# A change to a kernel

A Trainium2 kernel in raw Bass. Each change is traced through the code before it is run; then its result is given, and at the end why.

## The inputs

From the reference program:

~~~python
kernel_name = 'mk_macaron_d1_jaxref_r8_b2c473'
_drawn_inputs = setup_inputs
def setup_inputs(seed: int=0):
    np.random.seed(seed)
    _w = jnp.asarray
    def _L0_attn_setup():
        import jax, jax.numpy as jnp
        import numpy as np
        HIDDEN = 512
        HEAD_DIM = 128
        N_Q_HEADS = 32
        N_KV_HEADS = 8
        SLIDING_WINDOW = 128
        ROPE_THETA = 10000.0
        BATCH, SEQ = (1, 256)
        def _rope(t, pos):
            d = t.shape[-1]
            half = d // 2
            inv_freq = ROPE_THETA ** (-jnp.arange(half, dtype=jnp.float32) / half)
            ang = pos[:, None].astype(jnp.float32) * inv_freq[None, :]
            cos = jnp.cos(ang)[None, :, None, :]
            sin = jnp.sin(ang)[None, :, None, :]
            t1, t2 = (t[..., :half], t[..., half:])
            return jnp.concatenate([t1 * cos - t2 * sin, t1 * sin + t2 * cos], axis=-1)
        key = jax.random.key(seed)
        ks = jax.random.split(key, 5)
        w_scale = HIDDEN ** (-0.5)
        return {'x': jax.random.normal(ks[0], (BATCH, SEQ, HIDDEN), jnp.float32), 'wq': jax.random.normal(ks[1], (HIDDEN, N_Q_HEADS * HEAD_DIM), jnp.float32) * w_scale, 'wk': jax.random.normal(ks[2], (HIDDEN, N_KV_HEADS * HEAD_DIM), jnp.float32) * w_scale, 'wv': jax.random.normal(ks[3], (HIDDEN, N_KV_HEADS * HEAD_DIM), jnp.float32) * w_scale, 'wo': jax.random.normal(ks[4], (N_Q_HEADS * HEAD_DIM, HIDDEN), jnp.float32) * w_scale}
    _L0_attn_in = _L0_attn_setup()
    def _L0_ffn_setup():
        import jax, jax.numpy as jnp
        import numpy as np
        B, S, D, O, E, R = (2, 512, 512, 512, 8, 16)
        TOP_K = 2
        SCALING = 32.0 / 16.0
        key = jax.random.key(seed)
        k = jax.random.split(key, 6)
        x = jax.random.normal(k[0], (B, S, D), dtype=jnp.float32)
        W_base = jax.random.normal(k[1], (O, D), dtype=jnp.float32) * 0.02
        b_base = jax.random.normal(k[2], (O,), dtype=jnp.float32) * 0.02
        W_router = jax.random.normal(k[3], (E, D), dtype=jnp.float32) * 0.01
        lora_A = jax.random.normal(k[4], (E, R, D), dtype=jnp.float32) * (1.0 / np.sqrt(D))
        lora_B = jax.random.normal(k[5], (E, O, R), dtype=jnp.float32) * 0.02
        return {'x': x, 'W_base': W_base, 'b_base': b_base, 'W_router': W_router, 'lora_A': lora_A, 'lora_B': lora_B}
    _L0_ffn_in = _L0_ffn_setup()
    _d = {'L0_attn_x': _L0_attn_in['x'], 'L0_attn_wq': _L0_attn_in['wq'], 'L0_attn_wk': _L0_attn_in['wk'], 'L0_attn_wv': _L0_attn_in['wv'], 'L0_attn_wo': _L0_attn_in['wo'], 'L0_ffn_W_base': _L0_ffn_in['W_base'], 'L0_ffn_b_base': _L0_ffn_in['b_base'], 'L0_ffn_W_router': _L0_ffn_in['W_router'], 'L0_ffn_lora_A': _L0_ffn_in['lora_A'], 'L0_ffn_lora_B': _L0_ffn_in['lora_B']}
    _x0 = _d['L0_attn_x']
    _d['L0_attn_x'] = jax.random.normal(jax.random.fold_in(jax.random.key(seed), 1), (4, 256, 512), dtype=_x0.dtype)
    del _x0
    return _d
def setup_inputs(seed=0):
    import zlib
    import numpy as np
    out = dict(_drawn_inputs(seed))
    spreads = {}
    factors = {}
    for name, (base, spread) in spreads.items():
        noise = np.random.default_rng([zlib.crc32(name.encode()), seed]).standard_normal(out[name].shape)
        drawn = base * np.exp(spread * noise) if base else spread * noise
        out[name] = jnp.asarray(drawn.astype(out[name].dtype))
    for name, factor in factors.items():
        out[name] = (out[name] * factor).astype(out[name].dtype)
    return out
~~~

## The kernel

This version passes the check below. Parts that the changes do not touch are left out, as marked.

~~~python
from contextlib import ExitStack
import numpy as np
import concourse.bass as bass
import concourse.mybir as mybir
from concourse.alu_op_type import AluOpType as ALU
F32 = mybir.dt.float32
F32R = mybir.dt.float32r
I32 = mybir.dt.int32
ACT = mybir.ActivationFunctionType
P = 128
BATCH, SEQ, HID = 4, 256, 512
TOK = BATCH * SEQ
NT = TOK // P
KT = HID // P
HEADS, KV, DH = 32, 8, 128
G = HEADS // KV
WINDOW = 128
EXPERTS, RANK, OUT = 8, 16, 512
ER = EXPERTS * RANK
ARW = ER + EXPERTS
# ... lines 21 to 29 left out
RING = 5
# ... lines 31 to 34 left out
PASSES = ((0, 0), (0, 1), (1, 0))
assert WINDOW == P and SEQ == 2 * P and OUT == HID and G * DH == HID
def constants():
    ident = np.eye(P, dtype=np.float32)
# ... lines 39 to 50 left out
def macaron(nc, x_in, wq, wk, wv, wo, w_base, b_base, w_router, lora_a, lora_b, ident_in, mask_in, rope_in, out):
    ctx = ExitStack()
    with ctx:
        def sb(name, shape, dt=F32):
            return ctx.enter_context(nc.sbuf_tensor(name, shape, dt))
        def sem(name):
            return ctx.enter_context(nc.semaphore(name))
        x = sb("x", [P, NT, HID])
        xnT = [sb(f"xnT_{s}", [P, KT, TOK], F32R) for s in ("hi", "lo")]
        ident = sb("ident", [P, P])
        mask = sb("mask", [P, 3 * P])
        rope = sb("rope", [P, 4, SEQ])
        half_bias = sb("half_bias", [P, OUT])
        ar = [sb(f"ar_{s}", [P, KT, ARW], F32R) for s in ("hi", "lo")]
        lb = [sb(f"lb_{s}", [P, OUT], F32R) for s in ("hi", "lo")]
        raw = sb("raw", [P, RING, HID])
        wq_s = [sb(f"wq_{s}", [P, KT, G * DH], F32R) for s in ("hi", "lo")]
        wk_s = [sb(f"wk_{s}", [P, KT, DH], F32R) for s in ("hi", "lo")]
        wv_s = [sb(f"wv_{s}", [P, KT, DH], F32R) for s in ("hi", "lo")]
        wo_s = [sb(f"wo_{s}", [P, G, HID], F32R) for s in ("hi", "lo")]
        q = [sb(f"q_{s}", [P, 2, G, HALF], F32R) for s in ("hi", "lo")]
        k_both = sb("k_hi_lo", [P, 2, 2, HALF], F32R)
        k = [k_both[:, s, :, :] for s in range(2)]
        v = [sb(f"v_{s}", [P, 2, HT, DH], F32R) for s in ("hi", "lo")]
        swap = sb("swap", [P, 2, HID])
        rot = sb("rot", [P, 2, HID])
        sm = sb("sm", [P, 2, 3 * P])
        prob = sb("prob", [P, 2, 3 * P])
        pT = [sb(f"pT_{s}", [P, 3, G, P], F32R) for s in ("hi", "lo")]
        oT = [sb(f"oT_{s}", [P, 2, 2, G, P], F32R) for s in ("hi", "lo")]
# ... lines 81 to 85 left out
        stats = sb("stats", [P, NT, 6])
        mv = sb("mv", [P, NT, 2])
        var = sb("var", [P, NT])
        rstd = sb("rstd", [P, NT])
# ... lines 90 to 92 left out
        esub = sb("esub", [P, 2, 8])
        ebuf = sb("ebuf", [P, 2, 2, 16])
# ... lines 95 to 100 left out
        ones_b = prob[:, :, :].rearrange("p a c -> p (a c)")
        b_stage, ones = ones_b[0:1, 0:OUT], ones_b[0:1, OUT:OUT + P]
        wb = [q[s][:, 0, :, :] for s in range(2)]
# ... lines 104 to 110 stand in the diff
        la_landed, lbr_landed, b_landed = sem("lora_a_landed"), sem("lora_b_landed"), sem("bias_landed")
# ... lines 112 to 118 stand in the diff
        ht_done, hthi_done, htlo_done = sem("hT_done"), sem("hT_hi"), sem("hT_lo")
        out_done, x_out = sem("ffn_out_done"), sem("ffn_x_done")
        stored = sem("stored")
        raw_landed = [sem(f"raw_landed{i}") for i in range(RING)]
        conv_hi, conv_lo, wo_lo = sem("w_hi_done"), sem("w_lo_done"), sem("wo_lo_done")
        a_done, a_free = sem("proj_done"), sem("proj_bank_read")
        vcopy_done, vt_done = sem("vT_copied"), sem("v_transposed")
        swap_done, t2_done, sum_done = sem("swap_done"), sem("sin_done"), sem("rope_sum_done")
        qhi_done, qlo_done, vhi_done = sem("qk_hi"), sem("qk_lo"), sem("v_hi")
        part_done = sem("part_scores_done")
        s_done, min_done, exp_done = sem("scores_done"), sem("min_done"), sem("exp_done")
        rinv_done, norm_done = sem("rinv_done"), sem("norm_done")
        t_done, pthi_done, ptlo_done = sem("pT_done"), sem("pT_hi"), sem("pT_lo")
        pv_done, othi_done, otlo_done = sem("pv_done"), sem("oT_hi"), sem("oT_lo")
        c_done, x_added = sem("wo_done"), sem("attn_x_done")
# ... lines 134 to 157 left out
        def _(sp):
            sp.dma_start(ident[:, :], ident_in).then_inc(ident_landed, 16)
# ... lines 160 to 165 stand in the diff
                sp.dma_start(raw[:, slot, :] if len(src.shape) == 2 else
                             raw[:, slot, :].rearrange("p (t n) -> p t n", t=KT), src).then_inc(raw_landed[slot], 16)
# ... lines 168 to 171 left out
            def group(g, last):
# ... lines 173 to 175 left out
                for kind, i in order:
# ... lines 177 to 182 left out
                    elif kind == "q":
                        if i < WO_POOL:
                            sp.wait_ge(conv_lo, wo_lo_pool(g, i))
                        else:
                            sp.wait_ge(wo_lo, wo_lo_dve(g, i))
                        off, src = 5 + i, wq_src(g + 1, i)
                    else:
# ... lines 190 to 202 stand in the diff
            with sp.Fori(1, KV - 1) as g:
                group(g, False)
            group(KV - 1, True)
            sp.wait_ge(kept, 32)
            sp.wait_ge(s_done, SLOTS * (2 * KV - 1))
# ... lines 208 to 210 left out
            for t in range(NT):
                sp.wait_ge(x_out, NT + t + 1)
                sp.dma_start(ov[:, t, :], x[:, t, :]).then_inc(stored, 16)
            sp.wait_ge(stored, 16 * NT)
        @block.gpsimd
        def _(pool):
# ... lines 217 to 229 stand in the diff
                if len(hi.shape) == 3:
                    src = src.rearrange("p (t n) -> p t n", t=KT)
                nc.gpsimd.tensor_tensor(lo, src, hi.bitcast(F32), ALU.subtract).then_inc(conv_lo, 1)
# ... lines 233 to 238 left out
            def rope_sum(j, m):
                r = 5 * j + m
                pool.wait_ge(t2_done, r + 1)
                pool.wait_ge(a_free, 6 * j + m + 1)
                nc.gpsimd.tensor_tensor(rot[:, m % 2, :], rot[:, m % 2, :], swap[:, m % 2, :],
                                        ALU.add).then_inc(sum_done, 1)
            def rope_lo(j, m, par):
                r = 5 * j + m
                hi = k[0][:, par, :] if m == 0 else q[0][:, par, m - 1, :]
                lo = k[1][:, par, :] if m == 0 else q[1][:, par, m - 1, :]
                pool.wait_ge(qhi_done, r + 1)
                nc.gpsimd.tensor_tensor(lo, rot[:, m % 2, :], hi.bitcast(F32), ALU.subtract).then_inc(qlo_done, 1)
            def weights(g, hf, s, last):
# ... lines 252 to 256 left out
                if hf == 0 and s == 7 and not last:
                    for i in range(KT):
                        split_lo(wq_pos(g + 1, i), (6 + 5 + i) % RING, wq_s[0][:, i, :], wq_s[1][:, i, :])
                if hf == 1 and s == 2 and not last:
                    split_lo(wv_pos(g + 1), (6 + 9) % RING, wv_s[0][:, :, :], wv_s[1][:, :, :])
            def group(g, last):
# ... lines 263 to 337 stand in the diff
                if len(dst.shape) == 3:
                    src = src.rearrange("p (t n) -> p t n", t=KT)
                nc.scalar.activation(dst, src, ACT.Copy).then_inc(conv_hi, 1)
# ... lines 341 to 365 left out
            def rope_hi(j, m, par):
                r = 5 * j + m
                hi = k[0][:, par, :] if m == 0 else q[0][:, par, m - 1, :]
                act.wait_ge(sum_done, r + 1)
                wait(act, s_done, SLOTS * (j - 1))
                nc.scalar.activation(hi, rot[:, m % 2, :], ACT.Copy).then_inc(qhi_done, 1)
# ... lines 372 to 380 left out
            def softmax_exp(u, s):
                act.wait_ge(min_done, u + 1)
                wait(act, t_done, u - 1)
                for i, (lo, hi) in enumerate(((0, P), (P, 3 * P))):
                    last = nc.scalar.activation(prob[:, s % 2, lo:hi], sm[:, s % 2, lo:hi], ACT.Exp,
                                                bias=nmax[:, s % 2, i:i + 1], scale=-1.0,
# ... lines 387 to 393 left out
            def o_hi(beta, par):
                for i in range(2):
                    act.wait_ge(pv_done, 2 * beta + i + 1)
                    wait(act, c_done, 2 * (beta - 1))
                    nc.scalar.activation(oT[0][:, par, i, :, :], O[i][:, :].rearrange("p (h n) -> p h n", h=G),
                                         ACT.Copy).then_inc(othi_done, 1)
            def group(g, first, last):
                for hf in range(2):
                    for s in range(SLOTS):
                        u, beta, b = 16 * g + 8 * hf + s, 4 * g + 2 * hf + s // G, s // G
                        start = first and hf == 0
# ... lines 405 to 414 stand in the diff
                            rope_swap(2 * g + hf + 1, m)
                        if s % G == 1 and not (start and b == 0):
# ... lines 417 to 436 stand in the diff
                group(g, False, False)
# ... lines 438 to 444 stand in the diff
            def then(ins):
# ... lines 446 to 460 stand in the diff
                then(nc.vector.tensor_scalar(y.bitcast(I32), a.bitcast(I32), -1.0, RSQRT_MAGIC, ALU.mult, ALU.add))
                for _ in range(NEWTON):
# ... lines 463 to 478 stand in the diff
                arv = S[pr % 2][:, 0:2 * ARW].rearrange("p (i c) -> p i c", i=2)
                lg = arv[:, :, ER:ARW]
                eb = ebuf[:, pr % 2, :, :]
# ... lines 482 to 503 left out
                for i in range(2):
                    last = nc.vector.scalar_tensor_tensor(
                        sm[:, i, 0:ER].rearrange("p (e r) -> p e r", e=EXPERTS),
                        arv[:, i, 0:ER].rearrange("p (e r) -> p e r", e=EXPERTS), 2.0,
                        wgt[:, i, :].unsqueeze(2).broadcast_to([P, EXPERTS, RANK]), ALU.mult, ALU.mult)
                last.then_inc(hw_done, 1)
# ... lines 510 to 557 stand in the diff
            def rope_cos(j, m):
                r = 5 * j + m
                dve.wait_ge(swap_done, r + 1)
                wait(dve, qlo_done, {0: r, 1: r - 2}.get(m, r - 1))
                nc.vector.tensor_tensor(rot[:, m % 2, :].rearrange("p (b s) -> p b s", b=2),
# ... lines 563 to 568 stand in the diff
                                        v[0][:, par, :, :].bitcast(F32), ALU.subtract).then_inc(a_free, 1)
            def softmax_min(u, s):
# ... lines 571 to 573 left out
                nc.vector.tensor_tensor(part[:, :], sc[:, P:2 * P], mask[:, 0:P], ALU.add).then_inc(part_done, 1)
# ... lines 575 to 592 left out
            def o_lo(beta, par):
                for i in range(2):
                    dve.wait_ge(othi_done, 2 * beta + i + 1)
                    nc.vector.tensor_tensor(oT[1][:, par, i, :, :], O[i][:, :].rearrange("p (h n) -> p h n", h=G),
                                            oT[0][:, par, i, :, :].bitcast(F32), ALU.subtract).then_inc(otlo_done, 1)
            def x_add(beta, b, i):
# ... lines 599 to 604 stand in the diff
                    nc.vector.tensor_tensor(wo_s[1][:, i, :], raw[:, (6 + i) % RING, :], wo_s[0][:, i, :].bitcast(F32),
                                            ALU.subtract).then_inc(wo_lo, 1)
            def group(g, first, last):
                for hf in range(2):
                    for s in range(SLOTS):
# ... lines 610 to 623 left out
                            o_lo(beta - 1, (b + 1) % 2)
                        if not (start and s == 0):
# ... lines 626 to 672 stand in the diff
                last.then_inc(prep_tr, 1)
                pe.wait_ge(b_landed, 16)
                pe.wait_ge(preset, 1)
                mm(bank[7][:, :], ones, b_stage, start=True, stop=True).then_inc(prep_tr, 1)
            def x_transpose(ln, t):
                i = NT * ln + t
# ... lines 679 to 685 stand in the diff
                pe.wait_ge(xlo_done, NT * 2 * f + 2 * pr + 2)
                wait(pe, hw_done, p - 1)
                for i in range(2):
                    c = slice((2 * pr + i) * P, (2 * pr + i + 1) * P)
                    for n, (a, b) in enumerate(PASSES):
                        for d in range(KT):
# ... lines 692 to 740 stand in the diff
                    if i == 0:
                        wait(pe, a_free, 6 * j + m - 1)
                    if hf == 0 and i == 0 and m in (0, 1, 5):
                        pe.wait_ge(conv_hi, {0: wk_pos(g), 1: wq_pos(g, KT - 1), 5: wv_pos(g)}[m] + 1)
                    if hf == 0 and i == 2 * KT and m in (0, 1, 5):
                        pe.wait_ge(conv_lo, {0: wk_lo(g), 1: wq_lo(g, KT - 1), 5: wv_lo(g)}[m])
                    a, b = PASSES[i // KT]
                    d = i % KT
                    w = wk_s[a][:, d, :] if m == 0 else wv_s[a][:, d, :] if m == 5 else wq_s[a][:, d, (m - 1) * DH:m * DH]
                    last = mm(A[m % 2][:, :], w, xnT[b][:, d, hf * HALF:(hf + 1) * HALF],
                              start=(i == 0), stop=(i == 11))
                    if i == 11:
                        last.then_inc(a_done, 1)
# ... lines 754 to 802 left out
            def group(g, first, last):
                for hf in range(2):
                    j = 2 * g + hf
                    for s in range(SLOTS):
                        u, beta, b = 16 * g + 8 * hf + s, 4 * g + 2 * hf + s // G, 2 * hf + s // G
                        start = first and b == 0
                        scores(u, s, j, hf)
                        if s == 0:
# ... lines 811 to 816 stand in the diff
                        if not (start and s == 0):
                            p_transpose(u - 1, s - 1)
# ... lines 819 to 840 stand in the diff
    import concourse.bacc as bacc
    from concourse.bass_utils import run_bass_kernel_spmd
# ... lines 843 to 854 left out
~~~

## The check

Each version is built for the chip and then run in the instruction-level simulator with its race detector on. The run must end, and the outputs must be finite and agree with the reference within bounds. A version can fail by a data race, a semaphore race, a deadlock, NaN or inf, wrong values, a read of memory that it has not written, or a refusal by the build. The simulator fills memory that was never written with NaN and refuses most reads of bytes that still belong to an earlier tile.

## Change 1, to the kernel above

~~~diff
--- before.py
+++ after.py
@@ -104,7 +104,18 @@
         wb_keep = [nc.dram_tensor(f"wb_keep_{s}", [P, KT, OUT], F32, kind="Internal").ap() for s in ("hi", "lo")]
         bank = [ctx.enter_context(nc.psum_tensor(f"bank{i}", [P, 512], F32)) for i in range(8)]
         A, S, T, O, C = bank[0:2], bank[2:4], bank[4], bank[5:7], bank[7]
-        OUTB = [[bank[4], bank[5]], [bank[6], bank[7]]]
+        OUTB = [[[bank[4], bank[5]], [bank[6], bank[7]]], [[bank[0], bank[1]], [bank[6], bank[7]]]]
+        HTB = [bank[0], bank[4]]
+        def xt_bank(ln, t):
+            if ln == 1 and t >= NT // 2:
+                return S[t % 2]
+            if ln == 2 and t >= 2:
+                return bank[4 + t % 2]
+            return A[t % 2]
+        def xn_buf(ln, t):
+            if ln == 1:
+                return (prob, sm)[t % 2][:, :, P:3 * P]
+            return swap[:, t % 2, :].rearrange("p (a n) -> p a n", a=2)
         ident_landed, tables_landed = sem("ident_landed"), sem("tables_landed")
         x_landed = [sem(f"x_landed{i}") for i in range(NT // 2)]
         w_landed = [sem(f"ffn_w_landed{i}") for i in range(4)]
@@ -112,7 +123,7 @@
         preset = sem("preset")
         prep_tr, prep_hi, prep_lo = sem("prep_transposed"), sem("prep_hi"), sem("prep_lo")
         kept, refetched = sem("wb_kept"), sem("wb_refetched")
-        step = sem("dve_step")
+        step, aggr = sem("dve_step"), sem("mean_var_done")
         xn_done, tr_done, xhi_done, xlo_done = sem("xn_done"), sem("xT_done"), sem("xT_hi"), sem("xT_lo")
         biased = sem("bias_added")
         ar_done, esub_done, e_done, hw_done = sem("ar_done"), sem("esub_done"), sem("e_done"), sem("hw_done")
@@ -160,6 +171,9 @@
             xv = x_in.rearrange("b (s p) d -> p (b s) d", p=P)
             for i in range(NT // 2):
                 sp.dma_start(x[:, 2 * i:2 * i + 2, :], xv[:, 2 * i:2 * i + 2, :]).then_inc(x_landed[i], 16)
+                if i == 0:
+                    sp.dma_start(raw[:, 4, :], lora_a.rearrange("e r d -> (e r) d")).then_inc(la_landed, 16)
+                    sp.dma_start(rot[0:EXPERTS, 1, :], w_router).then_inc(la_landed, 16)
             sp.dma_start(mask[:, :], mask_in).then_inc(tables_landed, 16)
             sp.dma_start(rope[:, :, :], rope_in).then_inc(tables_landed, 16)
             def piece(slot, src):
@@ -190,13 +204,13 @@
                         sp.wait_ge(conv_lo, wk_lo(g + 1))
                         off, src = 9, wk_src(wv, g + 1)
                     piece((6 + off) % RING, src)
-            sp.wait_ge(prep_tr, 5)
+            sp.wait_ge(prep_tr, 6)
             piece(0, wk_src(wk, 0))
             for i in range(KT):
                 piece((1 + i) % RING, wq_src(0, i))
             sp.wait_ge(conv_lo, wk_lo(0))
             piece(5 % RING, wk_src(wv, 0))
-            sp.wait_ge(prep_lo, 4)
+            sp.wait_ge(prep_lo, 6)
             for s in range(2):
                 sp.dma_start(wb_keep[s], wb[s].bitcast(F32)).then_inc(kept, 16)
             group(0, False)
@@ -217,13 +231,11 @@
             nc.gpsimd.memset(ones, 1.0).then_inc(preset, 1)
             nc.gpsimd.memset(ebuf[:, :, :, :], -1.0).then_inc(preset, 1)
             nc.gpsimd.memset(two[:, :, :], -1.0).then_inc(preset, 1)
-            def bias(f):
-                ln = 2 * f
-                if f == 0:
+            def bias(f, t):
+                if f == 0 and t == 0:
                     pool.wait_ge(prep_hi, 8)
-                for t in range(NT):
-                    pool.wait_ge(xn_done, NT * ln + t + 1)
-                    nc.gpsimd.tensor_tensor(x[:, t, :], x[:, t, :], half_bias[:, :], ALU.add).then_inc(biased, 1)
+                pool.wait_ge(xn_done, NT * 2 * f + t + 1)
+                nc.gpsimd.tensor_tensor(x[:, t, :], x[:, t, :], half_bias[:, :], ALU.add).then_inc(biased, 1)
             def split_lo(n, slot, hi, lo):
                 pool.wait_ge(conv_hi, n + 1)
                 src = raw[:, slot, :]
@@ -263,75 +275,72 @@
                 for hf in range(2):
                     for s in range(SLOTS):
                         split, m = (ENDS.get(c) if not (last and hf == 1) else None for c in (s - 1, s))
-                        if split is not None and split < 5:
-                            rope_lo(2 * g + hf + 1, split, 1 - hf)
                         if m is not None and m < 5:
                             rope_sin(2 * g + hf + 1, m)
                             rope_sum(2 * g + hf + 1, m)
+                        if split is not None and split < 5:
+                            rope_lo(2 * g + hf + 1, split, 1 - hf)
                         weights(g, hf, s, last)
-            bias(0)
+            for t in range(NT // 2):
+                bias(0, t)
             split_lo(0, 0, wk_s[0][:, :, :], wk_s[1][:, :, :])
             for i in range(KT):
                 split_lo(1 + i, (1 + i) % RING, wq_s[0][:, i, :], wq_s[1][:, i, :])
+            for t in range(NT // 2, NT):
+                bias(0, t)
             split_lo(5, 0, wv_s[0][:, :, :], wv_s[1][:, :, :])
             for m in range(6):
                 if m < 5:
                     rope_sin(0, m)
-                    rope_sum(0, m)
                 if m:
                     rope_lo(0, m - 1, 0)
             group(0, False)
             with pool.Fori(1, KV - 1) as g:
                 group(g, False)
             group(KV - 1, True)
-            bias(1)
+            for t in range(NT):
+                bias(1, t)
         @block.scalar
         def _(act):
             wbv = w_base.rearrange("(c p) d -> p c d", p=P)
             for c in range(OUT // P):
                 act.dma_start(raw[:, c, :], wbv[:, c, :]).then_inc(w_landed[c], 16)
-            act.dma_start(raw[:, 4, :], lora_a.rearrange("e r d -> (e r) d")).then_inc(la_landed, 16)
-            act.dma_start(rot[0:EXPERTS, 1, :], w_router).then_inc(la_landed, 16)
             lbv = rot[:, 0, :].rearrange("p (c e r) -> p c e r", c=OUT // P, e=EXPERTS)
             for c in range(OUT // P):
                 act.dma_start(lbv[:, c, :, :], lora_b[:, c * P:(c + 1) * P, :].rearrange("e p r -> p e r")).then_inc(lbr_landed, 16)
             act.dma_start(b_stage, b_base.rearrange("(a n) -> a n", a=1)).then_inc(b_landed, 16)
-            for d in range(KT):
-                act.wait_ge(prep_tr, d + 1)
-                nc.scalar.activation(wb[0][:, d, :], bank[d][:, :], ACT.Copy).then_inc(prep_hi, 1)
-            act.wait_ge(prep_tr, 5)
-            nc.scalar.activation(ar[0][:, :, 0:ER], bank[4][:, :].rearrange("p (t n) -> p t n", t=KT),
-                                 ACT.Copy).then_inc(prep_hi, 1)
-            act.wait_ge(prep_tr, 6)
-            nc.scalar.activation(ar[0][:, :, ER:ARW], bank[5][:, 0:KT * EXPERTS].rearrange("p (t n) -> p t n", t=KT),
-                                 ACT.Copy).then_inc(prep_hi, 1)
-            act.wait_ge(prep_tr, 7)
-            nc.scalar.activation(lb[0][:, :], bank[6][:, :], ACT.Copy).then_inc(prep_hi, 1)
-            act.wait_ge(prep_tr, 8)
-            nc.scalar.activation(half_bias[:, :], bank[7][:, :], ACT.Copy, scale=0.5).then_inc(prep_hi, 1)
+            def prepare():
+                act.wait_ge(prep_tr, 1)
+                nc.scalar.activation(ar[0][:, :, 0:ER], bank[2][:, :].rearrange("p (t n) -> p t n", t=KT),
+                                     ACT.Copy).then_inc(prep_hi, 1)
+                act.wait_ge(prep_tr, 2)
+                nc.scalar.activation(ar[0][:, :, ER:ARW], bank[3][:, 0:KT * EXPERTS].rearrange("p (t n) -> p t n", t=KT),
+                                     ACT.Copy).then_inc(prep_hi, 1)
+                for d in range(KT):
+                    act.wait_ge(prep_tr, 3 + d)
+                    nc.scalar.activation(wb[0][:, d, :], bank[4 + d][:, :], ACT.Copy).then_inc(prep_hi, 1)
+            def prepare_lora_b():
+                act.wait_ge(prep_tr, 7)
+                nc.scalar.activation(lb[0][:, :], bank[6][:, :], ACT.Copy).then_inc(prep_hi, 1)
+                act.wait_ge(prep_tr, 8)
+                nc.scalar.activation(half_bias[:, :], bank[7][:, :], ACT.Copy, scale=0.5).then_inc(prep_hi, 1)
             def x_hi(ln, t):
                 i = NT * ln + t
                 act.wait_ge(tr_done, i + 1)
-                nc.scalar.activation(xnT[0][:, :, t * P:(t + 1) * P], A[i % 2][:, :].rearrange("p (c n) -> p c n", c=KT),
-                                     ACT.Copy).then_inc(xhi_done, 1)
+                nc.scalar.activation(xnT[0][:, :, t * P:(t + 1) * P],
+                                     xt_bank(ln, t)[:, :].rearrange("p (c n) -> p c n", c=KT), ACT.Copy).then_inc(xhi_done, 1)
             def ht_hi(f, pr):
                 p = 4 * f + pr
                 act.wait_ge(ht_done, p + 1)
                 wait(act, out_done, NT * f + 2 * (pr - 1))
-                nc.scalar.activation(oT[0][:, pr % 2, 0, 0:2, :], A[0][:, 0:2 * P].rearrange("p (i n) -> p i n", i=2),
+                nc.scalar.activation(oT[0][:, pr % 2, 0, 0:2, :], HTB[f][:, 0:2 * P].rearrange("p (i n) -> p i n", i=2),
                                      ACT.Copy).then_inc(hthi_done, 1)
-            def ffn(f):
-                for pr in range(NT // 2):
-                    p = 4 * f + pr
-                    x_hi(2 * f, 2 * pr)
-                    x_hi(2 * f, 2 * pr + 1)
-                    if pr:
-                        ht_hi(f, pr - 1)
-                    act.wait_ge(esub_done, p + 1)
-                    if p == 0:
-                        act.wait_ge(preset, 3)
-                    nc.scalar.activation(ebuf[:, pr % 2, :, 0:EXPERTS], esub[:, :, :], ACT.Exp).then_inc(e_done, 1)
-                ht_hi(f, NT // 2 - 1)
+            def router_exp(f, pr):
+                p = 4 * f + pr
+                act.wait_ge(esub_done, p + 1)
+                if p == 0:
+                    act.wait_ge(preset, 3)
+                nc.scalar.activation(ebuf[:, pr % 2, :, 0:EXPERTS], esub[:, :, :], ACT.Exp).then_inc(e_done, 1)
             def split_hi(n, slot, count, dst):
                 act.wait_ge(raw_landed[slot], 16 * count)
                 src = raw[:, slot, :]
@@ -405,10 +414,11 @@
                         if s == 0:
                             v_hi(2 * g + hf, hf)
                         softmax_exp(u, s)
+                        if last and hf == 1 and s == 3:
+                            x_hi(2, 0)
+                            x_hi(2, 1)
                         weights(g, hf, s, last, (0, 1))
                         split, m = (ENDS.get(c) if not (last and hf == 1) else None for c in (s - 1, s))
-                        if split is not None and split < 5:
-                            rope_hi(2 * g + hf + 1, split, 1 - hf)
                         if m == 5:
                             v_copy(2 * g + hf + 1)
                         elif m is not None:
@@ -417,20 +427,36 @@
                             o_hi(beta - 1, (b + 1) % 2)
                         if not (start and s == 0):
                             p_hi(u - 1, s - 1, beta - (s % G == 0))
+                        if split is not None and split < 5:
+                            rope_hi(2 * g + hf + 1, split, 1 - hf)
                         weights(g, hf, s, last, (2, 3))
-            ffn(0)
-            for t in range(NT):
+            prepare()
+            for pr in range(NT // 2):
+                x_hi(0, 2 * pr)
+                x_hi(0, 2 * pr + 1)
+                if pr == 1:
+                    prepare_lora_b()
+                if pr:
+                    ht_hi(0, pr - 1)
+                router_exp(0, pr)
+                if pr == 1:
+                    split_hi(0, 0, 1, wk_s[0][:, :, :])
+                    for i in range(KT):
+                        split_hi(1 + i, (1 + i) % RING, 1, wq_s[0][:, i, :])
+                if pr == 2:
+                    split_hi(5, 0, 2, wv_s[0][:, :, :])
+            for t in range(NT // 2):
                 x_hi(1, t)
-            split_hi(0, 0, 1, wk_s[0][:, :, :])
-            for i in range(KT):
-                split_hi(1 + i, (1 + i) % RING, 1, wq_s[0][:, i, :])
-            split_hi(5, 0, 2, wv_s[0][:, :, :])
+            ht_hi(0, NT // 2 - 1)
             act.wait_ge(kept, 32)
             for m in range(6):
                 if m < 5:
                     rope_swap(0, m)
                 if m:
                     rope_hi(0, m - 1, 0)
+                if m in (0, 2):
+                    x_hi(1, 4 + m)
+                    x_hi(1, 5 + m)
             v_copy(0)
             group(0, True, False)
             with act.Fori(1, KV - 1) as g:
@@ -438,7 +464,16 @@
             group(KV - 1, False, True)
             p_hi(16 * KV - 1, SLOTS - 1, 4 * KV - 1)
             o_hi(4 * KV - 1, 1)
-            ffn(1)
+            router_exp(1, 0)
+            x_hi(2, 2)
+            x_hi(2, 3)
+            for pr in range(1, NT // 2):
+                if pr > 1:
+                    x_hi(2, 2 * pr)
+                    x_hi(2, 2 * pr + 1)
+                ht_hi(1, pr - 1)
+                router_exp(1, pr)
+            ht_hi(1, NT // 2 - 1)
         @block.vector
         def _(dve):
             steps = [0]
@@ -446,15 +481,17 @@
                 steps[0] += 1
                 ins.then_inc(step, 1)
                 dve.wait_ge(step, steps[0])
-            def norm_stats(ln, h):
-                t0, t1 = 4 * h, 4 * h + 4
-                for t in range(t0, t1):
-                    if ln == 0 and t % 2 == 0:
-                        dve.wait_ge(x_landed[t // 2], 16)
-                    then(nc.vector.bn_stats(stats[:, t, :], x[:, t, :]))
-                for t in range(t0, t1):
-                    last = nc.vector.bn_aggr(mv[:, t, :], stats[:, t, :])
-                then(last)
+            def norm_stats(ln, t):
+                if ln == 0 and t % 2 == 0:
+                    dve.wait_ge(x_landed[t // 2], 16)
+                elif ln == 1:
+                    dve.wait_ge(x_out, t + 1)
+                elif ln == 2:
+                    dve.wait_ge(x_added, 8 * (KV - 1) + t + 1)
+                then(nc.vector.bn_stats(stats[:, t, :], x[:, t, :]))
+                nc.vector.bn_aggr(mv[:, t, :], stats[:, t, :]).then_inc(aggr, 1)
+            def norm_rstd(ln, t0, t1):
+                dve.wait_ge(aggr, NT * ln + t1)
                 vr, y, a, b = var[:, t0:t1], rstd[:, t0:t1], nt1[:, t0:t1], nt2[:, t0:t1]
                 then(nc.vector.tensor_scalar(vr, mv[:, t0:t1, 1], EPS, None, ALU.add))
                 then(nc.vector.tensor_scalar(a.bitcast(I32), vr.bitcast(I32), 1, None, ALU.logical_shift_right))
@@ -463,16 +500,20 @@
                     then(nc.vector.tensor_tensor(a, y, y, ALU.mult))
                     then(nc.vector.scalar_tensor_tensor(b, a, -0.5, vr, ALU.mult, ALU.mult))
                     then(nc.vector.scalar_tensor_tensor(y, b, 1.5, y, ALU.add, ALU.mult))
+            def norm(ln, t0, t1):
+                for t in range(t0, t1):
+                    norm_stats(ln, t)
+                norm_rstd(ln, t0, t1)
             def xn(ln, t):
                 i = NT * ln + t
                 wait(dve, tr_done, i - 1)
-                nc.vector.tensor_scalar(swap[:, i % 2, :], x[:, t, :], mv[:, t, 0:1], rstd[:, t:t + 1],
+                nc.vector.tensor_scalar(xn_buf(ln, t), x[:, t, :].rearrange("p (a n) -> p a n", a=2), mv[:, t, 0:1], rstd[:, t:t + 1],
                                         ALU.subtract, ALU.mult).then_inc(xn_done, 1)
             def x_lo(ln, t):
                 i = NT * ln + t
                 dve.wait_ge(xhi_done, i + 1)
                 c = slice(t * P, (t + 1) * P)
-                nc.vector.tensor_tensor(xnT[1][:, :, c], A[i % 2][:, :].rearrange("p (c n) -> p c n", c=KT),
+                nc.vector.tensor_tensor(xnT[1][:, :, c], xt_bank(ln, t)[:, :].rearrange("p (c n) -> p c n", c=KT),
                                         xnT[0][:, :, c].bitcast(F32), ALU.subtract).then_inc(xlo_done, 1)
             def router(f, pr):
                 p = 4 * f + pr
@@ -510,48 +551,28 @@
             def ht_lo(f, pr):
                 p = 4 * f + pr
                 dve.wait_ge(hthi_done, p + 1)
-                nc.vector.tensor_tensor(oT[1][:, pr % 2, 0, 0:2, :], A[0][:, 0:2 * P].rearrange("p (i n) -> p i n", i=2),
+                nc.vector.tensor_tensor(oT[1][:, pr % 2, 0, 0:2, :], HTB[f][:, 0:2 * P].rearrange("p (i n) -> p i n", i=2),
                                         oT[0][:, pr % 2, 0, 0:2, :].bitcast(F32), ALU.subtract).then_inc(htlo_done, 1)
             def ffn_out(f, pr):
                 for i in range(2):
                     t = 2 * pr + i
                     dve.wait_ge(out_done, NT * f + t + 1)
                     dve.wait_ge(biased, NT * f + t + 1)
-                    nc.vector.scalar_tensor_tensor(x[:, t, :], OUTB[pr % 2][i][:, :], 0.5, x[:, t, :],
+                    nc.vector.scalar_tensor_tensor(x[:, t, :], OUTB[f][pr % 2][i][:, :], 0.5, x[:, t, :],
                                                    ALU.mult, ALU.add).then_inc(x_out, 1)
-            def ffn(f):
-                ln = 2 * f
-                norm_stats(ln, 0)
-                xn(ln, 0)
-                xn(ln, 1)
-                if f == 0:
-                    prepare()
-                for pr in range(NT // 2):
-                    x_lo(ln, 2 * pr)
-                    x_lo(ln, 2 * pr + 1)
-                    if pr == 0:
-                        norm_stats(ln, 1)
-                    if pr < NT // 2 - 1:
-                        xn(ln, 2 * pr + 2)
-                        xn(ln, 2 * pr + 3)
-                    if pr:
-                        ht_lo(f, pr - 1)
-                    router(f, pr)
-                    if pr:
-                        ffn_out(f, pr - 1)
-                ht_lo(f, NT // 2 - 1)
-                ffn_out(f, NT // 2 - 1)
-            def prepare():
+            def prepare_router():
+                dve.wait_ge(prep_hi, 1)
+                nc.vector.tensor_tensor(ar[1][:, :, 0:ER], bank[2][:, :].rearrange("p (t n) -> p t n", t=KT),
+                                        ar[0][:, :, 0:ER].bitcast(F32), ALU.subtract).then_inc(prep_lo, 1)
+                dve.wait_ge(prep_hi, 2)
+                nc.vector.tensor_tensor(ar[1][:, :, ER:ARW], bank[3][:, 0:KT * EXPERTS].rearrange("p (t n) -> p t n", t=KT),
+                                        ar[0][:, :, ER:ARW].bitcast(F32), ALU.subtract).then_inc(prep_lo, 1)
+            def prepare_dense():
                 for d in range(KT):
-                    dve.wait_ge(prep_hi, d + 1)
-                    nc.vector.tensor_tensor(wb[1][:, d, :], bank[d][:, :], wb[0][:, d, :].bitcast(F32),
+                    dve.wait_ge(prep_hi, 3 + d)
+                    nc.vector.tensor_tensor(wb[1][:, d, :], bank[4 + d][:, :], wb[0][:, d, :].bitcast(F32),
                                             ALU.subtract).then_inc(prep_lo, 1)
-                dve.wait_ge(prep_hi, 5)
-                nc.vector.tensor_tensor(ar[1][:, :, 0:ER], bank[4][:, :].rearrange("p (t n) -> p t n", t=KT),
-                                        ar[0][:, :, 0:ER].bitcast(F32), ALU.subtract).then_inc(prep_lo, 1)
-                dve.wait_ge(prep_hi, 6)
-                nc.vector.tensor_tensor(ar[1][:, :, ER:ARW], bank[5][:, 0:KT * EXPERTS].rearrange("p (t n) -> p t n", t=KT),
-                                        ar[0][:, :, ER:ARW].bitcast(F32), ALU.subtract).then_inc(prep_lo, 1)
+            def prepare_lora_b():
                 dve.wait_ge(prep_hi, 7)
                 nc.vector.tensor_tensor(lb[1][:, :], bank[6][:, :], lb[0][:, :].bitcast(F32),
                                         ALU.subtract).then_inc(prep_lo, 1)
@@ -563,6 +584,12 @@
                                         A[m % 2][:, :].rearrange("p (b s) -> p b s", b=2),
                                         rope[:, 0 if m == 0 else 2, :].unsqueeze(1).broadcast_to([P, 2, SEQ]),
                                         ALU.mult).then_inc(a_free, 1)
+            def rope_sum(j, m):
+                r = 5 * j + m
+                dve.wait_ge(t2_done, r + 1)
+                dve.wait_ge(a_free, 6 * j + m + 1)
+                nc.vector.tensor_tensor(rot[:, m % 2, :], rot[:, m % 2, :], swap[:, m % 2, :],
+                                        ALU.add).then_inc(sum_done, 1)
             def v_lo(j, par):
                 dve.wait_ge(vhi_done, j + 1)
                 nc.vector.tensor_tensor(v[1][:, par, :, :], A[1][:, :].rearrange("p (t n) -> p t n", t=HT),
@@ -599,6 +626,21 @@
                 dve.wait_ge(c_done, 2 * beta + i + 1)
                 wait(dve, x_added, 2 * beta + i)
                 nc.vector.tensor_tensor(x[:, 2 * b + i, :], C[:, :], x[:, 2 * b + i, :], ALU.add).then_inc(x_added, 1)
+            def ffn_start(s):
+                if s in (0, 4):
+                    norm_stats(2, s // 2)
+                    norm_stats(2, s // 2 + 1)
+                if s in (1, 5):
+                    norm_rstd(2, s // 2, s // 2 + 2)
+                if s == 2:
+                    dve.wait_ge(sum_done, 5 * 2 * KV)
+                    dve.wait_ge(vt_done, 2 * KV)
+                if s in (2, 6):
+                    xn(2, s // 2 - 1)
+                    xn(2, s // 2)
+                if s == 3:
+                    x_lo(2, 0)
+                    x_lo(2, 1)
             def wo_split(g):
                 for i in range(WO_POOL, G):
                     dve.wait_ge(conv_hi, wo_pos(g, i) + 1)
@@ -626,47 +668,105 @@
                             p_lo(u - 1, s - 1)
                         if hf == 0 and s == 5:
                             wo_split(g)
-            ffn(0)
-            norm_stats(1, 0)
-            norm_stats(1, 1)
-            xn(1, 0)
-            xn(1, 1)
-            for t in range(NT):
-                x_lo(1, t)
-                if t + 2 < NT:
-                    xn(1, t + 2)
+                        if last and hf == 1:
+                            ffn_start(s)
+            norm(0, 0, 2)
+            xn(0, 0)
+            xn(0, 1)
+            prepare_router()
+            x_lo(0, 0)
+            x_lo(0, 1)
+            prepare_dense()
+            norm(0, 2, NT)
+            xn(0, 2)
+            xn(0, 3)
+            router(0, 0)
+            for pr in range(1, NT // 2):
+                x_lo(0, 2 * pr)
+                x_lo(0, 2 * pr + 1)
+                if pr == 1:
+                    prepare_lora_b()
+                following = (0, 2 * pr + 2) if pr < NT // 2 - 1 else (1, 0)
+                xn(following[0], following[1])
+                xn(following[0], following[1] + 1)
+                ht_lo(0, pr - 1)
+                router(0, pr)
+                if pr == NT // 2 - 1:
+                    x_lo(1, 0)
+                    x_lo(1, 1)
+                    xn(1, 2)
+                    xn(1, 3)
+                ffn_out(0, pr - 1)
+                norm_stats(1, 2 * pr - 2)
+                norm_stats(1, 2 * pr - 1)
+                if pr == 2:
+                    norm_rstd(1, 0, 4)
+            x_lo(1, 2)
+            x_lo(1, 3)
+            ht_lo(0, NT // 2 - 1)
+            ffn_out(0, NT // 2 - 1)
+            norm_stats(1, NT - 2)
+            norm_stats(1, NT - 1)
+            norm_rstd(1, 4, NT)
+            xn(1, 4)
+            xn(1, 5)
             dve.wait_ge(tables_landed, 32)
-            for m in range(5):
-                rope_cos(0, m)
+            for m in range(6):
+                if m < 5:
+                    rope_cos(0, m)
+                if m:
+                    rope_sum(0, m - 1)
+                if m in (0, 2):
+                    x_lo(1, 4 + m)
+                    x_lo(1, 5 + m)
+                if m == 0:
+                    xn(1, 6)
+                    xn(1, 7)
             group(0, True, False)
             with dve.Fori(1, KV - 1) as g:
                 group(g, False, False)
             group(KV - 1, False, True)
+            x_add(4 * KV - 2, BATCH - 2, 1)
             p_lo(16 * KV - 1, SLOTS - 1)
             o_lo(4 * KV - 1, 1)
-            x_add(4 * KV - 2, BATCH - 2, 1)
+            router(1, 0)
             x_add(4 * KV - 1, BATCH - 1, 0)
+            x_lo(2, 2)
+            x_lo(2, 3)
             x_add(4 * KV - 1, BATCH - 1, 1)
-            ffn(1)
+            norm(2, 4, NT)
+            for pr in range(1, NT // 2):
+                if pr > 1:
+                    x_lo(2, 2 * pr)
+                    x_lo(2, 2 * pr + 1)
+                if pr < NT // 2 - 1:
+                    xn(2, 2 * pr + 2)
+                    xn(2, 2 * pr + 3)
+                ht_lo(1, pr - 1)
+                router(1, pr)
+                ffn_out(1, pr - 1)
+            ht_lo(1, NT // 2 - 1)
+            ffn_out(1, NT // 2 - 1)
         @block.tensor
         def _(pe):
             mm, tp = nc.tensor.matmul, nc.tensor.transpose
             def prepare():
                 pe.wait_ge(ident_landed, 16)
+                pe.wait_ge(la_landed, 32)
+                for d in range(KT):
+                    last = tp(bank[2][:, d * P:(d + 1) * P], raw[:, 4, d * P:(d + 1) * P], ident[:, :])
+                last.then_inc(prep_tr, 1)
+                for d in range(KT):
+                    last = tp(bank[3][:, d * EXPERTS:(d + 1) * EXPERTS], rot[0:EXPERTS, 1, d * P:(d + 1) * P],
+                              ident[0:EXPERTS, 0:EXPERTS])
+                last.then_inc(prep_tr, 1)
                 for c in range(OUT // P):
                     pe.wait_ge(w_landed[c], 16)
-                for d in range(KT):
-                    for c in range(OUT // P):
-                        last = tp(bank[d][:, c * P:(c + 1) * P], raw[:, c, d * P:(d + 1) * P], ident[:, :])
-                    last.then_inc(prep_tr, 1)
-                pe.wait_ge(la_landed, 32)
-                for d in range(KT):
-                    last = tp(bank[4][:, d * P:(d + 1) * P], raw[:, 4, d * P:(d + 1) * P], ident[:, :])
-                last.then_inc(prep_tr, 1)
-                for d in range(KT):
-                    last = tp(bank[5][:, d * EXPERTS:(d + 1) * EXPERTS], rot[0:EXPERTS, 1, d * P:(d + 1) * P],
-                              ident[0:EXPERTS, 0:EXPERTS])
-                last.then_inc(prep_tr, 1)
+                    for d in range(KT):
+                        last = tp(bank[4 + d][:, c * P:(c + 1) * P], raw[:, c, d * P:(d + 1) * P], ident[:, :])
+                        if c == OUT // P - 1:
+                            last.then_inc(prep_tr, 1)
+            def prepare_lora_b():
                 pe.wait_ge(lbr_landed, 16 * (OUT // P))
                 for c in range(OUT // P):
                     last = tp(bank[6][:, c * P:(c + 1) * P], rot[:, 0, c * P:(c + 1) * P], ident[:, :])
@@ -679,7 +779,7 @@
                 pe.wait_ge(xn_done, i + 1)
                 wait(pe, xlo_done, i - 1)
                 for c in range(KT):
-                    last = tp(A[i % 2][:, c * P:(c + 1) * P], swap[:, i % 2, c * P:(c + 1) * P], ident[:, :])
+                    last = tp(xt_bank(ln, t)[:, c * P:(c + 1) * P], xn_buf(ln, t)[:, c // 2, c % 2 * P:(c % 2 + 1) * P], ident[:, :])
                 last.then_inc(tr_done, 1)
             def lora_router(f, pr):
                 p = 4 * f + pr
@@ -692,49 +792,28 @@
                             last = mm(S[pr % 2][:, i * ARW:(i + 1) * ARW], xnT[a][:, d, c], ar[b][:, d, :],
                                       start=(n == 0 and d == 0), stop=(n == 2 and d == KT - 1))
                 last.then_inc(ar_done, 1)
-            def dense(f, pr):
-                if pr >= 2:
-                    pe.wait_ge(x_out, NT * f + 2 * pr - 2)
-                for i in range(2):
-                    c = slice((2 * pr + i) * P, (2 * pr + i + 1) * P)
-                    for n, (a, b) in enumerate(PASSES):
-                        for d in range(KT):
-                            mm(OUTB[pr % 2][i][:, :], xnT[a][:, d, c], wb[b][:, d, :],
-                               start=(n == 0 and d == 0), stop=False)
+            def dense(f, pr, lo=0, hi=24):
+                for step_ in range(lo, hi):
+                    i, n, d = step_ // 12, step_ % 12 // KT, step_ % KT
+                    if step_ == 0 and pr >= 2:
+                        pe.wait_ge(x_out, NT * f + 2 * pr - 2)
+                    a, b = PASSES[n]
+                    mm(OUTB[f][pr % 2][i][:, :], xnT[a][:, d, (2 * pr + i) * P:(2 * pr + i + 1) * P], wb[b][:, d, :],
+                       start=(n == 0 and d == 0), stop=False)
             def h_transpose(f, pr):
                 p = 4 * f + pr
                 pe.wait_ge(hw_done, p + 1)
-                pe.wait_ge(xlo_done, NT * 2 * f + min(NT, 2 * pr + 4))
+                pe.wait_ge(xlo_done, NT * 2 * f + (2 * pr + 3 if pr < NT // 2 - 1 else NT if f else NT + 3))
                 for i in range(2):
-                    last = tp(A[0][:, i * P:(i + 1) * P], sm[:, i, 0:ER], ident[:, :])
+                    last = tp(HTB[f][:, i * P:(i + 1) * P], sm[:, i, 0:ER], ident[:, :])
                 last.then_inc(ht_done, 1)
             def lora_out(f, pr):
                 pe.wait_ge(htlo_done, 4 * f + pr + 1)
                 for i in range(2):
                     for n, (a, b) in enumerate(PASSES):
-                        last = mm(OUTB[pr % 2][i][:, :], oT[a][:, pr % 2, 0, i, :], lb[b][:, :],
+                        last = mm(OUTB[f][pr % 2][i][:, :], oT[a][:, pr % 2, 0, i, :], lb[b][:, :],
                                   start=False, stop=(n == 2))
                     last.then_inc(out_done, 1)
-            def ffn(f):
-                if f == 0:
-                    pe.wait_ge(prep_lo, 7)
-                    pe.wait_ge(prep_hi, 8)
-                x_transpose(2 * f, 0)
-                x_transpose(2 * f, 1)
-                if f == 1:
-                    pe.wait_ge(refetched, 32)
-                for pr in range(NT // 2):
-                    lora_router(f, pr)
-                    if pr:
-                        lora_out(f, pr - 1)
-                    if pr < NT // 2 - 1:
-                        if pr:
-                            pe.wait_ge(htlo_done, 4 * f + pr)
-                        x_transpose(2 * f, 2 * pr + 2)
-                        x_transpose(2 * f, 2 * pr + 3)
-                    dense(f, pr)
-                    h_transpose(f, pr)
-                lora_out(f, NT // 2 - 1)
             def project(j, hf, lo, hi, g):
                 for n in range(lo, hi):
                     m, i = n // 12, n % 12
@@ -811,6 +890,14 @@
                             v_transpose(j)
                         if not (last and hf == 1):
                             project(j + 1, 1 - hf, FIRST[s], FIRST[s + 1], g + hf)
+                        elif s == 3:
+                            x_transpose(2, 0)
+                            x_transpose(2, 1)
+                        elif s >= 4:
+                            if s == 4:
+                                pe.wait_ge(refetched, 32)
+                                pe.wait_ge(xlo_done, 2 * NT + 2)
+                            dense(1, 0, 6 * (s - 4), 6 * (s - 3))
                         prev_hf = ((b - 1) % BATCH) // 2
                         if s % G == 1 and not start:
                             values(beta - 1, prev_hf, (b - 1) % 2, j - (s < G))
@@ -819,22 +906,65 @@
                         if s % G >= 2 and not start:
                             out_project(beta - 1, (b - 1) % 2, s % G - 2, g if b else g - 1)
             prepare()
-            ffn(0)
-            for t in range(NT):
-                if t == 0:
-                    pe.wait_ge(htlo_done, 4)
-                x_transpose(1, t)
+            x_transpose(0, 0)
+            x_transpose(0, 1)
+            pe.wait_ge(prep_lo, 2)
+            lora_router(0, 0)
+            x_transpose(0, 2)
+            x_transpose(0, 3)
+            pe.wait_ge(prep_lo, 6)
+            dense(0, 0)
+            prepare_lora_b()
+            h_transpose(0, 0)
+            for pr in range(1, NT // 2):
+                lora_router(0, pr)
+                if pr == 1:
+                    pe.wait_ge(prep_lo, 7)
+                    pe.wait_ge(prep_hi, 8)
+                lora_out(0, pr - 1)
+                following = (0, 2 * pr + 2) if pr < NT // 2 - 1 else (1, 0)
+                x_transpose(following[0], following[1])
+                x_transpose(following[0], following[1] + 1)
+                dense(0, pr)
+                if pr == NT // 2 - 1:
+                    x_transpose(1, 2)
+                    x_transpose(1, 3)
+                h_transpose(0, pr)
+            lora_out(0, NT // 2 - 1)
+            pe.wait_ge(xlo_done, NT + NT // 2)
+            for m in range(6):
+                project(0, 0, 12 * m, 12 * (m + 1), 0)
+                if m in (0, 2):
+                    x_transpose(1, 4 + m)
+                    x_transpose(1, 5 + m)
             pe.wait_ge(xlo_done, 2 * NT)
-            project(0, 0, 0, 6 * 12, 0)
             group(0, True, False)
             with pe.Fori(1, KV - 1) as g:
                 group(g, False, False)
             group(KV - 1, False, True)
+            pe.wait_ge(min_done, 16 * KV - 1)
+            lora_router(1, 0)
             p_transpose(16 * KV - 1, SLOTS - 1)
             values(4 * KV - 1, 1, 1, 2 * KV - 1)
             out_project(4 * KV - 1, 1, 0, KV - 1)
+            pe.wait_ge(ptlo_done, 16 * KV)
+            x_transpose(2, 2)
+            x_transpose(2, 3)
             out_project(4 * KV - 1, 1, 1, KV - 1)
-            ffn(1)
+            h_transpose(1, 0)
+            for pr in range(1, NT // 2):
+                if pr == 1:
+                    pe.wait_ge(min_done, 16 * KV)
+                lora_router(1, pr)
+                lora_out(1, pr - 1)
+                if pr < NT // 2 - 1:
+                    x_transpose(2, 2 * pr + 2)
+                    x_transpose(2, 2 * pr + 3)
+                if pr == 1:
+                    pe.wait_ge(x_added, 8 * KV)
+                dense(1, pr)
+                h_transpose(1, pr)
+            lora_out(1, NT // 2 - 1)
 _INS = ["L0_attn_x", "L0_attn_wq", "L0_attn_wk", "L0_attn_wv", "L0_attn_wo", "L0_ffn_W_base", "L0_ffn_b_base",
         "L0_ffn_W_router", "L0_ffn_lora_A", "L0_ffn_lora_B"]
 def kernel(**inputs):
~~~

### Trace

**Step 1. Hunks in order.**
- Tables: `OUTB[f]` (f=1 uses banks 0,1 and 6,7), `HTB` (bank 0, bank 4), `xt_bank`, `xn_buf` (`prob`/`sm` columns P:3P for ln 1, else `swap`). New semaphore `aggr`.
- SP: loads of `lora_a` into `raw[:,4]` and `w_router` into `rot[0:8,1]` move here; `prep_tr` 5→6, `prep_lo` 4→6.
- Pool: `bias` per tile; `rope_lo` after `rope_sin`/`rope_sum`; the j=0 sums leave.
- ACT: preparation reordered, `ffn` unrolled and interleaved, `rope_hi` later in a slot.
- DVE: per-tile norms, the j=0 `rope_sum`, `ffn_start` in the last half group, new tail.
- PE: preparation in banks 2..7, sliced `dense`, new interleaving and waits.

**Step 2. Are the preparation counts consistent?** PE increments `prep_tr`: 1 for lora_a (bank 2), 2 for router (bank 3), 3–6 for dense weights (banks 4–7), 7 for lora_b (bank 6), 8 for bias (bank 7). ACT `prepare` and `prepare_lora_b` wait 1, 2, 3+d, 7, 8 and raise `prep_hi` in that order. DVE waits 1, 2, 3+d, 7, giving `prep_lo` 2, 6, 7. SP reuses `raw[0..4]` after `prep_tr` 6, which covers all five slots. `wb_keep` goes out after `prep_lo` 6, when both halves of `wb` exist. `lora_router(0,0)` overwrites bank 2 after `prep_lo` 2; `dense(0,0)` takes banks 4 and 5 after `prep_lo` 6, which also frees 6 and 7 for lora_b and bias. `dense(0,1)` takes banks 6 and 7 behind `pe.wait_ge(prep_lo, 7)` and `pe.wait_ge(prep_hi, 8)`. Consistent.

**Step 3. Bank 0 shared by x transposes and h transposes, f=0.** `h_transpose(0,0)` waits `xlo_done` 3, so tile 2 has left A[0]. `x_transpose(0,4)` overwrites the bank after `lora_out(0,0)`, whose `htlo_done` 1 means both readers finished. A middle trip, pr=2: 2·2+3 = 7, tile 6, the last even tile. For pr=3, NT+3 = 11 covers tile (1,2), which was put in A[0] before `h_transpose(0,3)`. Projection into A[0] follows `lora_out(0,3)`, behind `htlo_done` 4.

**Step 4. Does the first FFN tail cycle?** PE pr=3 issues `x_transpose(1,0)`, `(1,1)`, `dense(0,3)`, `(1,2)`, `(1,3)`, then `h_transpose(0,3)`. Tile (1,2) needs `xn_done` 11; DVE reaches `xn(1,2)` after `x_lo(1,1)`, which needs ACT `x_hi(1,1)`. ACT issues that after `router_exp(0,3)` and before `ht_hi(0,3)`. `h_transpose(0,3)` then needs `x_lo(1,2)`, behind `ffn_out(0,2)`, whose `out_done` 6 came from the earlier `lora_out(0,2)`. Every edge points backwards.

**Step 5. Is x final when normed for ln 1?** DVE pr=1 does `ffn_out(0,0)` and stats of tiles 0,1; pr=2 does tiles 2,3 and `norm_rstd(1,0,4)`, waiting `aggr` 12 = 8+4. pr=3 starts `xn(1,0)`. Tiles 4,5 follow `ffn_out(0,2)`, tiles 6,7 follow `ffn_out(0,3)`, and `norm_rstd(1,4,NT)` waits 16. The self-wait on `aggr` orders `bn_aggr` before its readers, as the Trainium skill's VectorE page demands of same-engine read-after-write.

**Step 6. Are `prob` and `sm` columns P:3P free for ln 1?** The `b_stage` and `ones` row in `prob` is read by the bias matmul. `xn(1,0)` waits `tr_done` 7, raised by a later PE transpose; the TensorE page says MATMULs complete in program order. The router writes `sm[:, i, 0:ER]`, and ER = 128 = P, so columns are disjoint. `xn(1,2)` reuses `prob` after `tr_done` 9, when tile (1,0) was transposed. Softmax writes come after PE's scores, which follow all ln-1 transposes. Free.

**Step 7. Interleaving with the first projection.** Projection j=0 reads the columns of the first half; PE waits `xlo_done` 12, tiles 0–3. HALF itself is defined in omitted lines; two values of hf covering TOK make it 512. Tiles 4–7 go to banks 2 and 3, whose last router use is closed by `hw_done` 4 in `h_transpose(0,3)`. Tile 6 reuses bank 2 after `xlo_done` 13. `xlo_done` 16 precedes scores and the second half's projection.

**Step 8. `sum_done` now has two raisers: can a wait be met by the wrong one?** DVE gives 1–5, Pool 6 onwards. Pool's `rope_sum(1,0)` waits `a_free` 7, raised after `rope_cos(1,0)`, which waits `qlo_done` 5. That requires `rope_lo(0,4)`, hence `qhi_done` 5, hence `sum_done` 5. Pool's first increment is strictly after DVE's fifth. For j=0, `rope_cos(0,2)` needs `qlo_done` 1: DVE's sum 0 at m=1, ACT `rope_hi(0,0)` after `rope_swap(0,1)`, Pool `rope_lo` after `rope_sin(0,1)`. `rope_sin` and `rope_swap` bodies are omitted. No cycle in the printed edges.

**Step 9. Reordering inside the group slots.** Pool's `rope_sum(m)` waits `rope_cos(m)`, which needs `rope_lo` of m−2 and `rope_swap(m)`. ACT now issues `rope_swap(m)` before `rope_hi(m-1)` where both fall in one slot, and m−2 was handled at an earlier slot. m=0 waits for the previous j's `rope_lo(4)`, in an earlier slot too. ACT's old order would have served as well. ENDS is unseen, but split and m are always different roles.

**Step 10. `ffn_start`.** The last group's x_added for tile t is 56+t+1: tile 0 at 57, tile 3 at 60, produced by betas 28 and 29. The placement of `x_add` in the slots is omitted; PE produces beta 29 at s=2,3, before the s=4 statistics, and the tail leaves only x_add(30,·,1) onwards, so the adds must lie in slots up to then. `xn(2,0)` into `swap` waits `sum_done` 80 = 5·16 and `vt_done` 16, both raised without later DVE work. At s=3 PE transposes into A; DVE reached `xn(2,1)` at s=2, after the last rope and `v_lo` reads. `dense(1,0)` in slices 0–6, 6–12, 12–18, 18–24 waits `refetched` 32 and `xlo_done` 18 before overwriting A. The refetch into q parity 0 follows `s_done` 120, the end of j=14, the last even one.

**Step 11. Tail banks.** `lora_router(1,0)` writes bank 2 after `min_done` 127, u=126; pr=1 writes bank 3 after 128. `x_transpose(2,2)` takes T after `ptlo_done` 128. `x_transpose(2,3)` takes bank 5, O[0]: its readers are `o_hi`/`o_lo` of beta 31, i=0, and `out_project(31,·,0)` before it consumes that lo result (its wait is in omitted lines). `h_transpose(1,0)` waits `xlo_done` 19. `dense(1,1)` takes banks 6 and 7 after the second `out_project` and `x_added` 64.

**Step 12. Tail cycles.** DVE `router(1,0)` needs `ar_done` 5 and ACT's exp, after `o_hi(31)`; PE's `values` precedes without needing that router. `out_project(31,·,1)` needs C freed by `x_add` 63, issued before `x_lo(2,2)`. `h_transpose(1,1)` needs `xlo_done` 21, from DVE pr=2, past `ffn_out(1,0)` whose `lora_out(1,0)` is already issued. pr=3 waits 24, reached by DVE's pr=3 `x_lo`. `dense(1,2)` returns to banks 0,1 after `x_out` 10. `bias(1,t)` waits 17+t and `ffn_out` waits `biased`. All progress.

**Step 13. Weighing.** No fault was found. The riskiest new access is `x_transpose(2,3)` in O[0], which `out_project(4 * KV - 1, 1, 0, KV - 1)` ahead of it closes through the omitted wait on `otlo_done`; next come the early transposes and dense in A, closed by `xn_done` 17 and `xlo_done` 18. Remaining doubt lies in omitted bodies. The forecast is a pass.

Verdict before the run: it passes the check (chance of passing: 85 in 100).

### Result

The version passed the check.

## Why change 1 passed

A near version deadlocked:

~~~text
DeadlockException: Deadlock detected!
simulate(): machine quiescent with 17 timeline(s) still parked — deadlock:
  core 0 I-1946: parked on SemWait { wait: SyncWait { sync_type: semaphore, id: 123, ant_name: Some("xT_hi"), wait_mode: sem_ge_imm, wait_value: Some(15), wait_reg: None }, receive_overhead_ns: 7 }
  core 0 I-263: parked on SemWait { wait: SyncWait { sync_type: semaphore, id: 151, ant_name: Some("qk_hi"), wait_mode: sem_ge_imm, wait_value: Some(2), wait_reg: None }, receive_overhead_ns: 35 }
[cut]
~~~

From that version to this one:

~~~diff
--- before.py
+++ after.py
@@ -715,4 +715,6 @@
                 if m < 5:
                     rope_cos(0, m)
+                if m:
+                    rope_sum(0, m - 1)
                 if m in (0, 2):
                     x_lo(1, 4 + m)
@@ -721,6 +723,4 @@
                     xn(1, 6)
                     xn(1, 7)
-                if m:
-                    rope_sum(0, m - 1)
             group(0, True, False)
             with dve.Fori(1, KV - 1) as g:
~~~

The tightest place is the DVE loop over `m` in the first rope, where new `x_lo` calls sit beside the moved `rope_sum`. At m=2, `x_lo(1, 6)` has i = 14 and waits `xhi_done` 15. ACT's m=2 trip issues `rope_hi(0, 1)` before `x_hi(1, 6)`, and `rope_hi(0, 1)` waits `sum_done` 2, which is DVE's `rope_sum(0, 1)`. So that sum must precede `x_lo(1, 6)` on DVE. `rope_sum(0, m - 1)` stands directly after `rope_cos(0, m)` and before the `x_lo` pair; it waits only `t2_done` 2 and `a_free` 2.

The near version puts the sum after the `x_lo` and `xn` calls. DVE then waits at `x_lo(1, 6)` for `x_hi(1, 6)`, ACT waits in `rope_hi(0, 1)` for the sum, and the sum sits behind DVE's wait. The message fits: one instruction is parked on `xT_hi` 15, another on `qk_hi` 2, which is Pool's `rope_lo(0, 1)` waiting for that `rope_hi`. ACT's own wait is in the cut part, so that leg is read from the code. The rule comes from code and message: each engine stops at its first unmet wait, so a producer must not stand behind a wait that depends on it.

On a chip. No chip run of this version is shown, and a pass in the simulator leaves that open.

The trace in hindsight. The forecast was right. Step 8 came nearest: it traced sum, `rope_hi` and `rope_lo` for j=0 and found "No cycle in the printed edges". Yet it followed only sum 0 and never set `x_lo(1, 6)` (`xhi_done` 15) against `rope_sum(0, 1)`, where the near version stops; step 7 treated the same interleaving by columns, banks and PE's waits, not by the issue order of DVE and ACT. Step 9's "ENDS is unseen, but split and m are always different roles" is a guess. Steps 8 (`rope_sin`, `rope_swap`), 10 (placement of `x_add`, refetch) and 11 (`otlo_done` wait) rested on left-out lines; the pass settles these doubts for the simulator only.

To carry over. When a change moves a producer onto an engine that also runs interleaved work, compare the issue order of both engines call by call: the sum must stand before any wait whose producer queues behind that sum's consumer.
